# A change to a kernel

A Trainium2 kernel in raw Bass. Each change is traced through the code before it is run; then its result is given, and at the end why.

## The inputs

From the reference program:

~~~python
kernel_name = 'mk_seq_preln_d1_jaxref_r4_762ed8'
~~~

The reference program's inputs, by name, type and shape:

~~~text
L0_attn_x: float32 [8, 512, 256]
L0_attn_fWin: float32 [256, 1160]
L0_attn_fconvw: float32 [4, 1, 640]
L0_attn_fconvb: float32 [640]
L0_attn_fdtb: float32 [8]
L0_attn_fAlog: float32 [8]
L0_attn_fD: float32 [8]
L0_attn_fnormw: float32 [512]
L0_attn_fWout: float32 [512, 256]
L0_attn_bWin: float32 [256, 1160]
L0_attn_bconvw: float32 [4, 1, 640]
L0_attn_bconvb: float32 [640]
L0_attn_bdtb: float32 [8]
L0_attn_bAlog: float32 [8]
L0_attn_bD: float32 [8]
L0_attn_bnormw: float32 [512]
L0_attn_bWout: float32 [512, 256]
L0_attn_Wo: float32 [512, 256]
L0_attn_bo: float32 [256]
L0_ffn_W: float32 [256, 256]
L0_ffn_b: float32 [256]
L0_ffn_V_r: float32 [256, 32]
L0_ffn_C: float32 [256, 32]
~~~

## The kernel

This version passes the check below. Parts that the changes do not touch are left out, as marked.

~~~python
from contextlib import ExitStack
import concourse.bass as bass
from concourse import mybir
F32 = mybir.dt.float32
F32R = mybir.dt.float32r
BF16 = mybir.dt.bfloat16
ALU = mybir.AluOpType
ACT = mybir.ActivationFunctionType
P = 128
NB, T, D = 8, 512, 256
DI, NS, NH, HP = 512, 64, 8, 64
KW = 4
DPROJ = 2 * DI + 2 * NS + NH
Q = 128
NC = T // Q
KD = D // P
KI = DI // P
RANK = 32
EPS = 1e-5
A_FLOOR = -105.0
FAR = -32768.0
PIECES = 3
COLS = [2 * DI] + [DI + P * t for t in range(KI)] + [P * t for t in range(KI)]
NCONV = 1 + KI
NT = len(COLS)
ORDER = [list(range(NC)), list(reversed(range(NC)))]
LATER = [slice(Q, T), slice(0, T - Q)]
BC = ["h0", "h1", "p0", "h2", "h3", "p1", "h4", "h5", "p2", "h6", "h7", "p3"]
WEIGHTS = [f"w{n}" for n in range(2 * KI + 1)]
FFN = ["t0", "t1", "f0", "f1", "t2", "t3", "f2", "f3"]
START = (["a0", "a1", "dtm", "dtt"] + WEIGHTS[0:2 * KI] + ["0S"] + WEIGHTS[2 * KI:]
         + ["0bt", "0x0", "0x1", "0ST", "0x2", "0x3", "0g", "0s0", "0s1", "0s2", "1S", "1ST"])
LOOP = (["1bt", "1x0", "1x1", "1x2", "1x3", "1g", "a0", "a1", "1s0", "1s1", "dtm", "0ss", "1s2", "0o0", "dtt", "0o1", "0S"]
        + ["0bt", "0x0", "0x1", "0ST", "0x2", "0x3", "0g", "0s0", "0s1", "1ss", "0s2", "1S", "1o0", "1o1", "1ST"] + FFN)
LAST = ["1bt", "1x0", "1x1", "1x2", "1x3", "1g", "1s0", "1s1", "0ss", "1s2", "0o0", "0o1", "1o0", "1o1"] + FFN
assert len(START) % 2 == 0 and len(LOOP) % 2 == 0
def misc_use(phase, it, name):
    if phase == "start":
        n = START.index(name)
        return n % 2, n // 2
    if phase == "loop":
        n = len(START) + LOOP.index(name)
        return n % 2, it * (len(LOOP) // 2) + n // 2
    n = len(START) + (NB - 1) * len(LOOP) + LAST.index(name)
    return n % 2, n // 2
def build(nc, x, consts, selcol, win, convw, convb, dtb, alog, dskip, normw, woutT, wo, bo, ffT, ffb, vrT, cT, out):
    with ExitStack() as ctx:
        def sb(name, shape, dt=F32):
            return ctx.enter_context(nc.sbuf_tensor(name, shape, dt))
        def sem(name):
            return ctx.enter_context(nc.semaphore(name))
        cst = sb("cst", [P, 4, P])
        ident, upto, since, ones = (cst[:, i, :] for i in range(4))
        tri = [upto, since]
        identb = sb("identb", [P, P], BF16)
        selc = sb("selc", [P, NH])
        sel = sb("sel", [P, NH, P], BF16)
        selp = sb("selp", [P, NH, HP], BF16)
        hide = sb("hide", [P, 2, Q], BF16)
        halves = sb("halves", [P, 16])
        w_hi = sb("w_hi", [P, 2, KD, DPROJ - NH], F32R)
        w_lo = sb("w_lo", [P, 2, KD, DPROJ - NH], F32R)
        wdt_hi = sb("wdt_hi", [P, KD, P], F32R)
        wdt_lo = sb("wdt_lo", [P, KD, P], F32R)
        cw = sb("cw", [P, 2, NCONV, KW])
        cb = sb("cb", [P, 2, NCONV])
        dtb_sb = sb("dtb_sb", [2 * NH, 1])
        arow = sb("arow", [P, 2 * NH])
        abc = sb("abc", [P, NC, 2 * NH])
        dsk = sb("dsk", [P, 2, KI])
        nw = sb("nw", [P, 2, KI])
        wc = sb("wc", [P, 2, KI, D])
        wff = sb("wff", [P, KD, D])
        bo_sb = sb("bo_sb", [P, D])
# ... lines 75 to 84 left out
        NCH = NC * NH
# ... lines 86 to 107 left out
        st_bf = sb("st_bf", [P, 2, T], BF16)
# ... lines 109 to 117 left out
        gm = sb("gm", [P, T])
        lx = sb("lx", [P, 2, T])
        mx = sb("mx", [P, 4, T])
        es = sb("es", [P, 2, T])
        c2 = sb("c2", [P, 2, T])
# ... lines 123 to 128 left out
        NW = DPROJ - NH
# ... lines 130 to 133 left out
        raw_wo = xw[:].rearrange("p c n -> p (c n)")[:, 0:4 * D].rearrange("p (m n) -> p m n", m=4)
        raw_ffT = mx[:].rearrange("p c n -> p (c n)")[:, 0:KD * D].rearrange("p (k n) -> p k n", k=KD)
        raw_vrT = mx[0:RANK, 2, 0:D]
        raw_cT = mx[0:RANK, 2, D:2 * D]
        last_squares = xs[:, 0]
        def banks(name, n):
            return [ctx.enter_context(nc.psum_tensor(f"{name}{i}", [P, T], F32)) for i in range(n)]
        pj, sbk, py, mi = banks("pj", 2), banks("sbk", 2), banks("py", 2), banks("mi", 2)
        def ring(name):
            return [sem(f"{name}_full{i}") for i in range(2)], [sem(f"{name}_free{i}") for i in range(2)]
        pj_full, pj_free = ring("pj")
        sb_full, sb_free = ring("sb")
        py_full, py_free = ring("py")
        mi_full, mi_free = ring("mi")
        (passed, i_loaded, c_loaded, v_loaded, f_loaded, setup_done, wdt_hi_ready, wdt_lo_ready, a_exp, x_loaded,
         ln1_stats, ln1_mv, ln1_ve, ln1_rstd, xn_ready, xnt_hi_ready, xres_ready, na_ready, e_ready, u_ready, ln_ready,
         dt_step, r_ready, fin_step, al_ready, s_ready, wd_ready, w_ready, spc_step, spc_ready, conv_first,
         conv_step, bc_ready, xs_ready, xw_ready, m_ready, c2_ready, hs_ready, yg_ready, sq_step,
         sqsum_ready, ms_ready, rms_ready, ln2_stats, ln2_mv, ln2_ve, ln2_rstd, xn2_ready,
         otb_ready, out_stored) = (sem(n) for n in (
            "passed i_loaded c_loaded v_loaded f_loaded setup_done wdt_hi_ready wdt_lo_ready a_exp x_loaded "
            "ln1_stats ln1_mv ln1_ve ln1_rstd xn_ready xnt_hi_ready xres_ready na_ready e_ready u_ready ln_ready "
            "dt_step r_ready fin_step al_ready s_ready wd_ready w_ready spc_step spc_ready conv_first conv_step bc_ready "
            "xs_ready xw_ready m_ready c2_ready hs_ready yg_ready sq_step sqsum_ready ms_ready rms_ready "
            "ln2_stats ln2_mv ln2_ve ln2_rstd xn2_ready otb_ready out_stored").split())
        last_sq = sem("last_sq")
        w_loaded = [sem("w_loaded_f"), sem("w_loaded_b")]
        w_hi_ready = [sem("w_hi_ready_f"), sem("w_hi_ready_b")]
        w_lo_ready = [sem("w_lo_ready_f"), sem("w_lo_ready_b")]
        cc_loaded = [sem("cc_loaded_f"), sem("cc_loaded_b")]
        def pj_use(b, d, t):
            n = NT * d + t
            return n % 2, b * NT + n // 2
        def sb_use(b, d, name):
            n = len(BC) * d + BC.index(name)
            return n % 2, b * len(BC) + n // 2
        def py_use(b, d, p):
            n = KI * d + p
            return n % 2, b * KI + n // 2
        def alone(eng):
            eng.sem_inc(passed, 1)
        block = ctx.enter_context(nc.Block())
        @block.sync
        def _(sp):
            def load_win(d):
                for k in range(KD):
                    sp.dma_start(raw_w[d][k], win[d][P * k:P * k + P, 0:NW]).then_inc(w_loaded[d], 16)
# ... lines 181 to 206 left out
            def copy_c(b, d):
                sp.wait_ge(bc_ready, 2 * b + d + 1)
                for dst in (cc[0:NS, d, :], cc[NS:P, d, :], cz[0:NS, :]):
                    sp.dma_start(dst, bcm[NS:P, d, :]).then_inc(cc_loaded[d], 16)
            def store(phase, it, b, c):
                bank, used = misc_use(phase, it, f"f{c}")
                sp.wait_ge(mi_free[bank], used + 2)
                alone(sp)
                sp.dma_start(out[b, Q * c:Q * c + Q, :], ot[:, c, :]).then_inc(out_stored, 16)
            def load_x(b):
                sp.wait_ge(xres_ready, b)
                alone(sp)
                sp.dma_start(xin[:], x[b].rearrange("(c p) d -> p c d", p=P)).then_inc(x_loaded, 16)
            copy_c(0, 0)
            copy_c(0, 1)
            def turn(it, more):
                copy_c(it + 1, 0)
                store("loop", it, it, 0)
                store("loop", it, it, 1)
                copy_c(it + 1, 1)
                if more:
                    load_x(it + 2)
                store("loop", it, it, 2)
                store("loop", it, it, 3)
# ... lines 231 to 238 left out
        def _(pe):
            def misc(phase, it, name):
                bank, used = misc_use(phase, it, name)
                pe.wait_ge(mi_free[bank], used + 1)
                return mi[bank], mi_full[bank]
# ... lines 244 to 255 left out
            def norm_transposed(phase, it, b):
                pe.wait_ge(xn_ready, NC * b + NC)
                for k in range(KD):
                    ps, full = misc(phase, it, f"a{k}")
                    for c in range(NC):
                        mm = pe.transpose(ps[:, Q * c:Q * c + Q], xn[:, c, P * k:P * k + P], ident)
                    mm.then_inc(full, 1)
            def released(phase, it, name):
                bank, used = misc_use(phase, it, name)
                pe.wait_ge(mi_free[bank], used + 2)
            def wait_xnt(phase, it):
                for k in range(KD):
                    released(phase, it, f"a{k}")
                alone(pe)
            def three_passes(ps, hi, lo):
                for k in range(KD):
                    pe.matmul(ps[:], hi(k), xnt_hi[:, k, :], start=(k == 0), stop=False)
                    pe.matmul(ps[:], hi(k), xnt_lo[:, k, :], start=False, stop=False)
                    mm = pe.matmul(ps[:], lo(k), xnt_hi[:, k, :], start=False, stop=(k == KD - 1))
                return mm
            def project(b, d, t):
                bank, used = pj_use(b, d, t)
                pe.wait_ge(pj_free[bank], used + 1)
                c0 = COLS[t]
                three_passes(pj[bank], lambda k: w_hi[:, d, k, c0:c0 + P],
                             lambda k: w_lo[:, d, k, c0:c0 + P]).then_inc(pj_full[bank], 1)
            def dt_project(phase, it):
                ps, full = misc(phase, it, "dtm")
                three_passes(ps, lambda k: wdt_hi[:, k, :], lambda k: wdt_lo[:, k, :]).then_inc(full, 1)
            def dt_transposed(phase, it):
                released(phase, it, "dtm")
                alone(pe)
                ps, full = misc(phase, it, "dtt")
                alone(pe)
                for c in range(NC):
                    mm = pe.transpose(ps[:, 2 * NH * c:2 * NH * (c + 1)], dt_t[:, Q * c:Q * c + Q], ident[0:2 * NH, 0:2 * NH])
                mm.then_inc(full, 1)
            def sums(phase, it, b, d):
                pe.wait_ge(al_ready, 2 * b + d + 1)
                ps, full = misc(phase, it, f"{d}S")
                av = al[:, d].rearrange("p c h -> p (c h)")
                pe.matmul(ps[:, 0:NCH], tri[d], av, start=True, stop=True)
                pe.matmul(ps[:, NCH:2 * NCH], ones, av, start=True, stop=True).then_inc(full, 1)
            def s_transposed(phase, it, b, d):
                pe.wait_ge(spc_ready, 2 * b + d + 1)
                ps, full = misc(phase, it, f"{d}ST")
                alone(pe)
                pb = ps[:, 0:T // 2].bitcast(BF16)
                for c in range(NC):
                    mm = pe.transpose(pb[:, Q * c:Q * c + Q], spc[:, c, :], identb[:])
                mm.then_inc(full, 1)
            def spread(b, d, name):
                bank, used = sb_use(b, d, name)
                pe.wait_ge(sb_free[bank], used + 1)
                n = int(name[1])
                if name[0] == "p":
                    mm = pe.matmul(sbk[bank][:, LATER[d]], selp[:, 2 * n:2 * n + 2, :], st_bf[:, d, LATER[d]],
                                   start=True, stop=True)
                else:
                    pe.matmul(sbk[bank][:], sel[:, n, :], st_bf[:, d, :], start=True, stop=False)
                    mm = pe.matmul(sbk[bank][:], identb[:], hide[:, d, :].unsqueeze(1).broadcast_to([P, NC, Q]),
                                   start=False, stop=True)
                mm.then_inc(sb_full[bank], 1)
            def b_tokens(phase, it, d):
                ps, full = misc(phase, it, f"{d}bt")
                for c in range(NC):
                    mm = pe.transpose(ps[:, P * c:P * c + P], bcm[:, d, Q * c:Q * c + Q], ident)
                mm.then_inc(full, 1)
            def x_tokens(phase, it, d, j):
                ps, full = misc(phase, it, f"{d}x{j}")
                c = ORDER[d][j]
                for t in range(KI):
                    mm = pe.transpose(ps[:, P * t:P * t + P], xs[:, d, t, Q * c:Q * c + Q], ident)
                mm.then_inc(full, 1)
            def scores(phase, it, b, d):
                pe.wait_ge(cc_loaded[d], 48 * (b + 1))
                ps, full = misc(phase, it, f"{d}g")
                for c in range(NC):
                    mm = pe.matmul(ps[:, Q * c:Q * c + Q], bcm[:, d, Q * c:Q * c + Q], cz[:, Q * c:Q * c + Q],
                                   start=True, stop=True)
                mm.then_inc(full, 1)
            def state(phase, it, b, d, j):
                u = 2 * b + d
                if j == 0:
                    released(phase, it, f"{d}bt")
                pe.wait_ge(xw_ready, (NC - 1) * u + j + 1)
                ps, full = misc(phase, it, f"{d}s{j}")
                heads = xw[:, j, :].rearrange("p (r e q) -> p e r q", e=2, q=HP)
                for half in range(2):
                    mm = pe.matmul(ps[NS * half:NS * half + NS, 0:DI // 2].rearrange("p (r q) -> p r q", q=HP),
                                   btok[:, ORDER[d][j], :], heads[:, half], start=True, stop=True, skip_group_check=True)
                mm.then_inc(full, 1)
            def outputs(phase, it, b, d, p):
                u = 2 * b + d
                bank, used = py_use(b, d, p)
                pe.wait_ge(py_free[bank], used + 1)
                pe.wait_ge(m_ready, 2 + NH * u + 2 * p + 2)
                for c in range(NC):
                    for half in range(2):
                        h = 2 * p + half
                        pe.matmul(py[bank][HP * half:HP * half + HP, Q * c:Q * c + Q], xdt[:, c, HP * h:HP * h + HP],
                                  mx[:, h % 4, Q * c:Q * c + Q], start=(c == 0), stop=False, skip_group_check=True)
                if p == 0:
                    released(phase, it, f"{d}s{NC - 2}")
# ... lines 360 to 365 left out
            def squares(phase, it, b, d):
                pe.wait_ge(sqsum_ready, 2 * b + d + 1)
                ps, full = misc(phase, it, f"{d}ss")
                for c in range(NC):
                    mm = pe.matmul(ps[:, c:c + 1], sqsum[:, Q * c:Q * c + Q], ones[:, 0:1], start=True, stop=True)
                mm.then_inc(full, 1)
# ... lines 372 to 385 left out
                def mixed(t):
                    pe.wait_ge(yg_ready, KI * (2 * b + 1) + t + 1)
                    for c in range(NC):
                        i, half = c % 2, c // 2
                        mm = pe.matmul(ps[half][:, D * i:D * i + D], yg[:, 1, t, Q * c:Q * c + Q], wc[:, 1, t, :],
                                       start=(t == i == 0), stop=(t == KI - 1), skip_group_check=True)
                        if t == KI - 1 and i == 1:
                            mm.then_inc(full[half], 1)
                def square_sums(t):
                    pe.wait_ge(last_sq, t + 1)
                    for c in range(NC):
                        mm = pe.matmul(pj[bank][:, c:c + 1], last_squares[:, t, Q * c:Q * c + Q], ones[:, 0:1],
                                       start=(t == c == 0), stop=(t == KI - 1), skip_group_check=True)
                    return mm
# ... lines 400 to 404 left out
            def norm2_transposed(phase, it, b, c):
                pe.wait_ge(xn2_ready, NC * b + c + 1)
                ps, full = misc(phase, it, f"t{c}")
                for k in range(KD):
                    mm = pe.transpose(ps[:, P * k:P * k + P], xn2[:, c, P * k:P * k + P], ident)
                mm.then_inc(full, 1)
            def feed(phase, it, c):
                released(phase, it, f"t{c}")
                ps, full = misc(phase, it, f"f{c}")
                for k in range(KD):
                    mm = pe.matmul(ps[:, 0:D], xn2t[:, c % 2, k, :], wff[:, k, :], start=(k == 0), stop=(k == KD - 1))
                mm.then_inc(full, 1)
# ... lines 417 to 431 left out
            def reversed_scan(phase, it, b, nxt):
                more = phase == "loop"
                scan_start(phase, it, b, 1)
                scores(phase, it, b, 1)
                spread(b, 1, "p0")
                if more:
                    norm_transposed(phase, it, nxt)
                spread(b, 1, "h2")
                state(phase, it, b, 1, 0)
                spread(b, 1, "h3")
                state(phase, it, b, 1, 1)
                if more:
                    wait_xnt(phase, it)
                    dt_project(phase, it)
                    project(nxt, 0, 0)
                squares(phase, it, b, 0)
                spread(b, 1, "p1")
                spread(b, 1, "h4")
                state(phase, it, b, 1, 2)
                mix(phase, it, b, 0, 0)
                if more:
                    project(nxt, 0, 1)
                outputs(phase, it, b, 1, 0)
                if more:
                    project(nxt, 0, 2)
                    dt_transposed(phase, it)
                spread(b, 1, "h5")
                spread(b, 1, "p2")
                mix(phase, it, b, 0, 1)
                if more:
                    project(nxt, 0, 3)
                spread(b, 1, "h6")
                spread(b, 1, "h7")
                outputs(phase, it, b, 1, 1)
                spread(b, 1, "p3")
                if more:
                    project(nxt, 0, 4)
                outputs(phase, it, b, 1, 2)
                outputs(phase, it, b, 1, 3)
                if more:
                    project(nxt, 0, 5)
                    project(nxt, 0, 6)
                    sums(phase, it, nxt, 0)
                    project(nxt, 0, 7)
            def forward_scan(phase, it, b, last):
                more = phase == "loop"
                scan_start(phase, it, b, 0)
                project(b, 1, 0)
                scores(phase, it, b, 0)
                spread(b, 0, "p0")
                spread(b, 0, "h2")
                state(phase, it, b, 0, 0)
                spread(b, 0, "h3")
                state(phase, it, b, 0, 1)
                project(b, 1, 1)
                if more:
                    squares(phase, it, last, 1)
                spread(b, 0, "p1")
                spread(b, 0, "h4")
                state(phase, it, b, 0, 2)
                sums(phase, it, b, 1)
                if more:
                    mix(phase, it, last, 1, 0)
                outputs(phase, it, b, 0, 0)
                project(b, 1, 2)
                spread(b, 0, "h5")
                spread(b, 0, "p2")
                if more:
                    mix(phase, it, last, 1, 1)
                spread(b, 0, "h6")
                spread(b, 0, "h7")
                outputs(phase, it, b, 0, 1)
                s_transposed(phase, it, b, 1)
                outputs(phase, it, b, 0, 2)
                spread(b, 0, "p3")
                if more:
                    norm2_transposed(phase, it, last, 0)
                    norm2_transposed(phase, it, last, 1)
                project(b, 1, 3)
                if more:
                    feed(phase, it, 0)
                    feed(phase, it, 1)
                project(b, 1, 4)
                if more:
                    norm2_transposed(phase, it, last, 2)
                    norm2_transposed(phase, it, last, 3)
                outputs(phase, it, b, 0, 3)
                project(b, 1, 5)
                if more:
                    feed(phase, it, 2)
                    feed(phase, it, 3)
                project(b, 1, 6)
                project(b, 1, 7)
                released(phase, it, "1ST")
# ... lines 526 to 560 left out
        def _(act):
            def misc(phase, it, name):
                bank, used = misc_use(phase, it, name)
                act.wait_ge(mi_full[bank], used + 1)
                return mi[bank], mi_free[bank]
            def split_high(d):
                act.wait_ge(w_loaded[d], 16 * KD)
                for k in range(KD):
                    nc.scalar.activation(w_hi[:, d, k, :], raw_w[d][k], ACT.Copy).then_inc(w_hi_ready[d], 1)
            def split_dt_high():
                act.wait_ge(c_loaded, 16 * 3)
                act.wait_ge(setup_done, 1)
                nc.scalar.activation(wdt_hi[:], wdt, ACT.Copy).then_inc(wdt_hi_ready, 1)
                act.wait_ge(v_loaded, 16 * 8)
                nc.scalar.activation(arow[:], arow[:], ACT.Exp).then_inc(a_exp, 1)
            def fold_weights(uses):
                for n in uses:
                    d, t = divmod(n, KI)
                    ps, free = misc("start", 0, f"w{n}")
                    nc.scalar.activation(wc[:, d, t, :], ps[:, 0:D], ACT.Copy, scale=nw[:, d, t:t + 1]).then_inc(free, 1)
            def norm_high(phase, it):
                for k in range(KD):
                    ps, _ = misc(phase, it, f"a{k}")
                    nc.scalar.activation(xnt_hi[:, k, :], ps[:], ACT.Copy).then_inc(xnt_hi_ready, 1)
            def dt_bias(phase, it):
                if phase == "loop":
                    act.wait_ge(out_stored, 16 * NC * it + 1)
                ps, free = misc(phase, it, "dtm")
                nc.scalar.activation(dt_t, ps[0:2 * NH, :], ACT.Identity, bias=dtb_sb[:, 0:1]).then_inc(free, 1)
            def soft_exp(b):
                act.wait_ge(na_ready, b + 1)
                nc.scalar.activation(e[:], na[:], ACT.Exp).then_inc(e_ready, 1)
            def soft_log(b):
                act.wait_ge(u_ready, b + 1)
                nc.scalar.activation(lnu[:], u1[:], ACT.Ln).then_inc(ln_ready, 1)
            def s_pieces(phase, it, d):
                ps, free = misc(phase, it, f"{d}ST")
                nc.scalar.activation(st_bf[:, d, :], ps[:, 0:T // 2].bitcast(BF16), ACT.Copy).then_inc(free, 1)
            def conv_start(b, d, t):
                bank, used = pj_use(b, d, t)
                u = 2 * b + d
                if t == 0 and not (isinstance(b, int) and b == d == 0):
                    act.wait_ge(xs_ready, KI * u)
                act.wait_ge(pj_full[bank], used + 1)
                nc.scalar.activation(xc[:, t, :], pj[bank][:], ACT.Identity, bias=cb[:, d, t:t + 1],
                                     scale=cw[:, d, t, KW - 1:KW]).then_inc(conv_first, 1)
            def conv_end(b, d, t):
                bank, used = pj_use(b, d, t)
                if t == 0 and not (isinstance(b, int) and b == 0):
                    act.wait_ge(yg_ready, KI * (2 * b + d - 1))
                act.wait_ge(pj_free[bank], used + 2)
                dst, ready = (bcm[:, d, :], bc_ready) if t == 0 else (xs[:, d, t - 1, :], xs_ready)
                nc.scalar.activation(dst, xc[:, t, :], ACT.Silu).then_inc(ready, 1)
            def gate(b, d, t):
                bank, used = pj_use(b, d, t)
                act.wait_ge(pj_full[bank], used + 1)
                nc.scalar.activation(sz[:, d, t - NCONV, :], pj[bank][:], ACT.Silu).then_inc(pj_free[bank], 1)
            def decays(b, d):
                act.wait_ge(wd_ready, 2 * b + d + 1)
                nc.scalar.activation(w_end[:, d], wd[:, d], ACT.Exp)
                nc.scalar.activation(e_end[:, d], s_all[:, d, 1].rearrange("p c h -> p (c h)"), ACT.Exp).then_inc(w_ready, 1)
            def spread(b, d, name):
                u = 2 * b + d
                bank, used = sb_use(b, d, name)
                n = int(name[1])
                act.wait_ge(sb_full[bank], used + 1)
                if name[0] == "h":
                    act.wait_ge(m_ready, NH * u + n + 1)
                    for c in range(NC):
                        o = c * NH + n
                        i = nc.scalar.activation(lx[:, n % 2, Q * c:Q * c + Q], sbk[bank][:, Q * c:Q * c + Q], ACT.Exp,
                                                 bias=neg_s[:, d, o:o + 1])
                    i.then_inc(sb_free[bank], 1)
                else:
                    act.wait_ge(c2_ready, KI * u + n + 1)
                    nc.scalar.activation(es[:, n % 2, LATER[d]], sbk[bank][:, LATER[d]], ACT.Exp).then_inc(sb_free[bank], 1)
            def b_tokens(phase, it, d):
                ps, free = misc(phase, it, f"{d}bt")
                src = ps[:].rearrange("p (c n) -> p c n", c=NC)[:, :, 0:NS]
                nc.scalar.activation(btok[:], src, ACT.Copy).then_inc(free, 1)
            def norm2(phase, it, c):
                ps, free = misc(phase, it, f"t{c}")
                nc.scalar.activation(xn2t[:, c % 2], ps[:, 0:D].rearrange("p (k n) -> p k n", k=KD), ACT.Copy).then_inc(free, 1)
            def spreads(b, d, *names):
                for name in names:
                    spread(b, d, name)
            def conv_ends(b, d, *tiles):
                for t in tiles:
                    conv_end(b, d, t)
            def gates(b, d, *tiles):
                for t in tiles:
                    gate(b, d, t)
# ... lines 653 to 661 left out
            def reversed_scan(phase, it, b, nxt):
                more = phase == "loop"
                scan_start(phase, it, b, 1)
                spreads(b, 1, "p0", "h2", "h3")
                if more:
                    dt_bias(phase, it)
                    conv_start(nxt, 0, 0)
                spreads(b, 1, "p1", "h4")
                if more:
                    conv_start(nxt, 0, 1)
                    conv_start(nxt, 0, 2)
                    soft_exp(nxt)
                spreads(b, 1, "h5", "p2")
                if more:
                    conv_start(nxt, 0, 3)
                spreads(b, 1, "h6", "h7", "p3")
                if more:
                    soft_log(nxt)
                    conv_start(nxt, 0, 4)
                    conv_ends(nxt, 0, 0, 1, 2, 3, 4)
                    gates(nxt, 0, 5, 6, 7)
            def forward_scan(phase, it, b):
                more = phase == "loop"
                scan_start(phase, it, b, 0)
                spreads(b, 0, "p0", "h2", "h3")
                conv_start(b, 1, 0)
                spreads(b, 0, "p1", "h4")
                conv_start(b, 1, 1)
                conv_start(b, 1, 2)
                spreads(b, 0, "h5", "p2", "h6", "h7")
                s_pieces(phase, it, 1)
                spreads(b, 0, "p3")
                if more:
                    norm2(phase, it, 0)
                    norm2(phase, it, 1)
                conv_start(b, 1, 3)
                conv_ends(b, 1, 0, 1, 2)
                conv_start(b, 1, 4)
                if more:
                    norm2(phase, it, 2)
                    norm2(phase, it, 3)
                conv_ends(b, 1, 3, 4)
                gates(b, 1, 5, 6, 7)
# ... lines 705 to 707 left out
            conv_start(0, 0, 0)
            dt_bias("start", 0)
            conv_start(0, 0, 1)
            soft_exp(0)
            conv_start(0, 0, 2)
            soft_log(0)
            fold_weights([0, 1])
            conv_start(0, 0, 3)
            fold_weights([2, 3])
            conv_start(0, 0, 4)
            conv_ends(0, 0, 0, 1, 2)
            fold_weights([4, 5, 6, 7])
            split_high(1)
            conv_ends(0, 0, 3, 4)
            gates(0, 0, 5, 6, 7)
            forward_scan("start", 0, 0)
            with act.Fori(0, NB - 1) as it:
                reversed_scan("loop", it, it, it + 1)
                forward_scan("loop", it, it + 1)
            reversed_scan("last", 0, NB - 1, None)
            for t in range(KI):
                act.wait_ge(yg_ready, KI * (2 * NB - 1) + t + 1)
                nc.scalar.activation(last_squares[:, t, :], yg[:, 1, t, :], ACT.Square).then_inc(last_sq, 1)
            for c in range(NC):
                norm2("last", 0, c)
        @block.vector
        def _(dve):
            for s in (*pj_free, *sb_free, *py_free, *mi_free):
                dve.sem_inc(s, 1)
            for s in (m_ready, c2_ready):
                dve.sem_inc(s, 2)
            dve.sem_inc(out_stored, 1)
            def misc(phase, it, name):
                bank, used = misc_use(phase, it, name)
                dve.wait_ge(mi_full[bank], used + 1)
                return mi[bank], mi_free[bank]
            def setup():
                dve.memset(wdt[:, :, 2 * NH:P], 0.0)
                dve.memset(halves[:], -0.5).then_inc(setup_done, 1)
            def zeros():
                dve.memset(spc[:], 0.0)
                dve.memset(cz[NS:P, :], 0.0)
                dve.memset(hst[:], 0.0).then_inc(setup_done, 1)
            def selectors():
                dve.wait_ge(i_loaded, 16)
                dve.wait_ge(c_loaded, 16 * 3)
                dve.tensor_copy(identb[:], ident)
                for d in range(2):
                    dve.tensor_scalar(hide[:, d, :], tri[d], -FAR, FAR, ALU.mult, ALU.add)
                dve.tensor_copy(sel[:], selc[:].unsqueeze(2).broadcast_to([P, NH, P]))
                dve.tensor_copy(selp[:], selc[:].unsqueeze(2).broadcast_to([P, NH, HP]))
            def split_low(d):
                for k in range(KD):
                    dve.wait_ge(w_hi_ready[d], k + 1)
                    dve.tensor_tensor(w_lo[:, d, k, :], raw_w[d][k], w_hi[:, d, k, :].bitcast(F32),
                                      ALU.subtract).then_inc(w_lo_ready[d], 1)
            def split_dt_low():
                dve.wait_ge(wdt_hi_ready, 1)
                dve.tensor_tensor(wdt_lo[:], wdt, wdt_hi[:].bitcast(F32), ALU.subtract).then_inc(wdt_lo_ready, 1)
                dve.wait_ge(a_exp, 1)
                dve.tensor_scalar(abc[:], arow[:].unsqueeze(1).broadcast_to([P, NC, 2 * NH]), -1.0, None,
                                  ALU.mult)
            def fold_ffn():
                ps, free = misc("start", 0, f"w{2 * KI}")
                dve.tensor_tensor(wff[:], ps[:].rearrange("p (k n) -> p k n", k=KD), raw_ffT, ALU.add).then_inc(free, 1)
            def norm_stats(src, st, mv, stats, aggr, b):
                for c in range(NC):
                    dve.bn_stats(st[:, c, :], src[:, c, :]).then_inc(stats, 1)
                for c in range(NC):
                    dve.wait_ge(stats, NC * b + c + 1)
                    alone(dve)
                    dve.bn_aggr(mv[:, c, :], st[:, c, :]).then_inc(aggr, 1)
            def norm_scale(dst, src, mv, rstd, ready):
                for c in range(NC):
                    dve.tensor_scalar(dst[:, c, :], src[:, c, :], mv[:, c, 0:1], rstd[:, c:c + 1],
                                      ALU.subtract, ALU.mult).then_inc(ready, 1)
            def norm1_stats(b):
                dve.wait_ge(x_loaded, 16 * (b + 1))
                norm_stats(xin, st1, mv1, ln1_stats, ln1_mv, b)
            def norm1_scale(b):
                dve.wait_ge(ln1_rstd, b + 1)
                norm_scale(xn, xin, mv1, rstd1, xn_ready)
            def norm_low(phase, it, b):
                for k in range(KD):
                    ps, free = misc(phase, it, f"a{k}")
                    dve.wait_ge(xnt_hi_ready, KD * b + k + 1)
                    dve.tensor_tensor(xnt_lo[:, k, :], ps[:], xnt_hi[:, k, :].bitcast(F32), ALU.subtract).then_inc(free, 1)
            def soft_in(phase, it, b):
                ps, free = misc(phase, it, "dtt")
                dve.tensor_copy(v[:].rearrange("p c n -> p (c n)"), ps[:, 0:2 * NCH]).then_inc(free, 1)
                bank, used = misc_use(phase, it, "dtt")
                dve.wait_ge(free, used + 2)
                dve.scalar_tensor_tensor(na[:], v[:], -1.0, v[:], ALU.mult, ALU.min).then_inc(na_ready, 1)
            def soft_mid(b):
                dve.wait_ge(e_ready, b + 1)
                dve.tensor_scalar(u1[:], e[:], 1.0, None, ALU.add).then_inc(u_ready, 1)
                dve.wait_ge(u_ready, b + 1)
                dve.tensor_scalar(du[:], u1[:], -1.0, None, ALU.add).then_inc(dt_step, 1)
                dve.wait_ge(dt_step, 5 * b + 1)
                dve.scalar_tensor_tensor(dd[:], du[:], 0.0, du[:], ALU.is_equal, ALU.add).then_inc(dt_step, 1)
                dve.wait_ge(dt_step, 5 * b + 2)
                dve.reciprocal(rq[:], dd[:]).then_inc(dt_step, 1)
            def soft_out(b):
                dve.wait_ge(ln_ready, b + 1)
                dve.wait_ge(dt_step, 5 * b + 3)
                dve.tensor_tensor(r1[:], lnu[:], rq[:], ALU.mult).then_inc(dt_step, 1)
                dve.wait_ge(dt_step, 5 * b + 4)
                dve.scalar_tensor_tensor(r2[:], du[:], 0.0, r1[:], ALU.is_equal, ALU.add).then_inc(dt_step, 1)
                dve.wait_ge(dt_step, 5 * b + 5)
                dve.tensor_tensor(r3[:], r2[:], e[:], ALU.mult).then_inc(r_ready, 1)
            def dt_values(b, d):
                u = 2 * b + d
                cols = slice(NH * d, NH * d + NH)
                dve.wait_ge(r_ready, b + 1)
                dve.scalar_tensor_tensor(dt[:, d], v[:, :, cols], 0.0, r3[:, :, cols], ALU.max, ALU.add).then_inc(fin_step, 1)
                dve.wait_ge(fin_step, 2 * u + 1)
                dve.tensor_tensor(adt[:, d], dt[:, d], abc[:, :, cols], ALU.mult).then_inc(fin_step, 1)
                dve.wait_ge(fin_step, 2 * u + 2)
                dve.tensor_scalar(al[:, d], adt[:, d], A_FLOOR, None, ALU.max).then_inc(al_ready, 1)
            def s_values(phase, it, b, d):
                ps, free = misc(phase, it, f"{d}S")
                _, used = misc_use(phase, it, f"{d}S")
                dve.tensor_copy(s_all[:, d].rearrange("p s c h -> p (s c h)"), ps[:, 0:2 * NCH]).then_inc(free, 1)
                dve.wait_ge(free, used + 2)
                s, end = (s_all[:, d, i].rearrange("p c h -> p (c h)") for i in range(2))
                dve.tensor_scalar(neg_s[:, d], s, -1.0, None, ALU.mult).then_inc(s_ready, 1)
                dve.tensor_tensor(wd[:, d], end, s, ALU.subtract).then_inc(wd_ready, 1)
            def conv(b, d, t):
# ... lines 836 to 838 left out
                for s in range(1, KW):
                    to = slice(s, T) if d == 0 else slice(0, T - s)
                    of = slice(0, T - s) if d == 0 else slice(s, T)
                    if s > 1:
                        dve.wait_ge(conv_step, (KW - 2) * (NCONV * u + t) + s - 1)
                    i = dve.scalar_tensor_tensor(xc[:, t, to], pj[bank][:, of], cw[:, d, t, KW - 1 - s:KW - s],
                                                 xc[:, t, to], ALU.mult, ALU.add)
                    i.then_inc(pj_free[bank] if s == KW - 1 else conv_step, 1)
            def x_tokens(phase, it, d, j):
                ps, free = misc(phase, it, f"{d}x{j}")
                c = ORDER[d][j]
                dve.tensor_tensor(xdt[:, c, :].rearrange("p (h q) -> p h q", h=NH), ps[:].rearrange("p (h q) -> p h q", h=NH),
                                  dt[:, d, c, :].unsqueeze(2).broadcast_to([P, NH, HP]), ALU.mult).then_inc(free, 1)
            def scores(phase, it, b, d):
                ps, free = misc(phase, it, f"{d}g")
                dve.tensor_copy(gm[:], ps[:]).then_inc(free, 1)
            def weights(phase, it, b, d, h):
                u = 2 * b + d
                if h == 0:
                    bank, used = misc_use(phase, it, f"{d}g")
                    dve.wait_ge(mi_free[bank], used + 2)
                bank, used = sb_use(b, d, f"h{h}")
                dve.wait_ge(sb_free[bank], used + 2)
                dve.tensor_tensor(mx[:, h % 4, :], lx[:, h % 2, :], gm[:], ALU.mult).then_inc(m_ready, 1)
            def state(phase, it, b, d, j):
                u = 2 * b + d
                ps, free = misc(phase, it, f"{d}s{j}")
                if j:
                    dve.wait_ge(hs_ready, (NC - 2) * u + j)
                view = ps[:, 0:DI // 2].rearrange("p (r q) -> p r q", q=HP)
                for half in range(2):
                    lanes, cols = slice(HP * half, HP * half + HP), slice(HP * half, HP * half + HP)
                    if j == 0:
                        i = dve.tensor_copy(hst[lanes, j, :, cols], view[lanes])
                    else:
                        i = dve.tensor_tensor(hst[lanes, j, :, cols], view[lanes], hs[lanes, :, cols], ALU.add)
                i.then_inc(free, 1)
            def outputs(b, d, p):
                u = 2 * b + d
                bank, used = py_use(b, d, p)
                dve.wait_ge(py_full[bank], used + 1)
                dve.scalar_tensor_tensor(yg[:, d, p, :], xs[:, d, p, :], dsk[:, d, p:p + 1], py[bank][:], ALU.mult,
                                         ALU.add).then_inc(py_free[bank], 1)
            def gate(b, d, p):
                bank, used = py_use(b, d, p)
                dve.wait_ge(py_free[bank], used + 2)
                dve.tensor_tensor(yg[:, d, p, :], yg[:, d, p, :], sz[:, d, p, :], ALU.mult).then_inc(yg_ready, 1)
            def squares(phase, it, d):
                ps, free = misc(phase, it, f"{d}ss")
                dve.tensor_copy(ss[:, d, :], ps[:, 0:NC]).then_inc(free, 1)
            def mix(phase, it, b, d, half):
# ... lines 890 to 893 left out
                for i in range(2):
                    c = 2 * half + i
                    mm = dve.scalar_tensor_tensor(xres[:, c, :], ps[:, D * i:D * i + D], rms[:, d, c:c + 1], xres[:, c, :],
                                                  ALU.mult, ALU.add)
                mm.then_inc(free, 1)
            def norm2_stats(phase, it, b):
                for half in range(2):
                    bank, used = misc_use(phase, it, f"1o{half}")
                    dve.wait_ge(mi_free[bank], used + 2)
                norm_stats(xres, st2, mv2, ln2_stats, ln2_mv, b)
            def norm2_scale(b):
                dve.wait_ge(ln2_rstd, b + 1)
                norm_scale(xn2, xres, mv2, rstd2, xn2_ready)
            def feed(phase, it, b, c):
                ps, free = misc(phase, it, f"f{c}")
                if c == 0:
                    dve.wait_ge(otb_ready, b + 1)
                dve.tensor_tensor(ot[:, c, :], ps[:, 0:D], ot[:, c, :], ALU.add).then_inc(free, 1)
            def tokens(phase, it, d, *chunks):
                for j in chunks:
                    x_tokens(phase, it, d, j)
            def reversed_scan(phase, it, b, nxt):
                more = phase == "loop"
                def w(*heads):
                    for h in heads:
                        weights(phase, it, b, 1, h)
                if more:
                    norm1_stats(nxt)
                tokens(phase, it, 1, 0, 1, 2)
                if more:
                    norm1_scale(nxt)
                tokens(phase, it, 1, 3)
                scores(phase, it, b, 1)
                w(0)
                if more:
                    norm_low(phase, it, nxt)
                w(1)
                state(phase, it, b, 1, 0)
                w(2)
                state(phase, it, b, 1, 1)
                squares(phase, it, 0)
                w(3)
                state(phase, it, b, 1, 2)
                if more:
                    conv(nxt, 0, 0)
                mix(phase, it, b, 0, 0)
                if more:
                    conv(nxt, 0, 1)
                outputs(b, 1, 0)
                if more:
                    soft_in(phase, it, nxt)
                else:
                    gate(b, 1, 0)
                w(4)
                if more:
                    conv(nxt, 0, 2)
                mix(phase, it, b, 0, 1)
                w(5)
                if more:
                    conv(nxt, 0, 3)
                outputs(b, 1, 1)
                if not more:
                    gate(b, 1, 1)
                if more:
                    soft_mid(nxt)
                w(6, 7)
                outputs(b, 1, 2)
                if more:
                    conv(nxt, 0, 4)
                    soft_out(nxt)
                    dt_values(nxt, 0)
                    s_values(phase, it, nxt, 0)
                else:
                    gate(b, 1, 2)
                outputs(b, 1, 3)
                if not more:
                    gate(b, 1, 3)
            def forward_scan(phase, it, b, last):
                more = phase == "loop"
                def w(*heads):
                    for h in heads:
                        weights(phase, it, b, 0, h)
                tokens(phase, it, 0, *range(NC))
                dt_values(b, 1)
                scores(phase, it, b, 0)
                w(0, 1)
                state(phase, it, b, 0, 0)
                w(2)
                state(phase, it, b, 0, 1)
                if more:
                    squares(phase, it, 1)
                w(3)
                state(phase, it, b, 0, 2)
                conv(b, 1, 0)
                s_values(phase, it, b, 1)
                conv(b, 1, 1)
                if more:
                    mix(phase, it, last, 1, 0)
                outputs(b, 0, 0)
                w(4)
                conv(b, 1, 2)
                if more:
                    mix(phase, it, last, 1, 1)
                w(5)
                if more:
                    norm2_stats(phase, it, last)
                outputs(b, 0, 1)
                if more:
                    norm2_scale(last)
                w(6, 7)
                outputs(b, 0, 2)
                if more:
                    feed(phase, it, last, 0)
                    feed(phase, it, last, 1)
                conv(b, 1, 3)
                outputs(b, 0, 3)
                conv(b, 1, 4)
                if more:
                    feed(phase, it, last, 2)
                    feed(phase, it, last, 3)
# ... lines 1014 to 1049 left out
        def _(pool):
            def keep_x(b):
                pool.wait_ge(x_loaded, 16 * (b + 1))
                pool.tensor_tensor(xres[:], xin[:], bo_sb[:].unsqueeze(1).broadcast_to([P, NC, D]), ALU.add).then_inc(xres_ready, 1)
            def inv_sqrt(src, mid, dst, scale, mid_ready, ready, b):
                alone(pool)
                pool.tensor_scalar(mid, src, scale, EPS, ALU.mult, ALU.add).then_inc(mid_ready, 1)
                pool.wait_ge(mid_ready, b + 1)
                n = mid.shape[-1]
                pool.tensor_tensor(dst, mid, halves[:, 0:n], ALU.pow).then_inc(ready, 1)
            def norm1(b):
                pool.wait_ge(ln1_mv, NC * (b + 1))
                inv_sqrt(mv1[:, :, 1], ve1[:], rstd1[:], 1.0, ln1_ve, ln1_rstd, b)
            def norm2(b):
                pool.wait_ge(ln2_mv, NC * (b + 1))
                inv_sqrt(mv2[:, :, 1], ve2[:], rstd2[:], 1.0, ln2_ve, ln2_rstd, b)
            def root_mean_square(phase, it, b, d):
                bank, used = misc_use(phase, it, f"{d}ss")
                pool.wait_ge(mi_free[bank], used + 2)
                inv_sqrt(ss[:, d, :], ms[:, d, :], rms[:, d, :], 1.0 / DI, ms_ready, rms_ready, 2 * b + d)
# ... lines 1070 to 1085 left out
            def decayed_x(phase, it, b, d, j):
# ... lines 1087 to 1093 left out
                pool.tensor_tensor(xw[:, j, :].rearrange(hq, h=NH), xdt[:, c, :].rearrange(hq, h=NH),
                                   w_end[:, d, o:o + NH].unsqueeze(2).broadcast_to([P, NH, HP]), ALU.mult).then_inc(xw_ready, 1)
            def decayed_c(b, d, p):
                bank, used = sb_use(b, d, f"p{p}")
                pool.wait_ge(sb_free[bank], used + 2)
                if p >= 2:
                    bank, used = py_use(b, d, p - 2)
                    pool.wait_ge(py_full[bank], used + 1)
                pool.tensor_tensor(c2[:, p % 2, LATER[d]], cc[:, d, LATER[d]], es[:, p % 2, LATER[d]], ALU.mult).then_inc(c2_ready, 1)
            def decayed_state(phase, it, b, d, j):
                bank, used = misc_use(phase, it, f"{d}s{j - 1}")
                pool.wait_ge(mi_free[bank], used + 2)
                o = ORDER[d][j] * NH
                pool.tensor_tensor(hs[:].rearrange("p r (e q) -> p (r e) q", e=2),
                                   hst[:, j - 1].rearrange("p r (e q) -> p (r e) q", e=2),
                                   e_end[:, d, o:o + NH].unsqueeze(2).broadcast_to([P, NH, HP]), ALU.mult).then_inc(hs_ready, 1)
            def gate(b, d, p):
                bank, used = py_use(b, d, p)
                pool.wait_ge(py_free[bank], used + 2)
                pool.tensor_tensor(yg[:, d, p, :], yg[:, d, p, :], sz[:, d, p, :], ALU.mult).then_inc(yg_ready, 1)
            def squares(b, d, tiles):
                u = 2 * b + d
                n = 2 * KI - 2
                for t in tiles:
# ... lines 1118 to 1120 left out
                    to = sqsum if t == 0 else sq
                    pool.tensor_tensor(to[:], yg[:, d, t, :], yg[:, d, t, :], ALU.mult).then_inc(sq_step, 1)
                    if t:
                        pool.wait_ge(sq_step, n * u + 2 * t)
                        i = pool.tensor_tensor(sqsum[:], sqsum[:], sq[:], ALU.add)
                        i.then_inc(sqsum_ready if t == KI - 1 else sq_step, 1)
            def result_bias(phase, it, b):
                bank, used = misc_use(phase, it, "1o1")
                pool.wait_ge(mi_free[bank], used + 2)
                pool.wait_ge(out_stored, 16 * NC * b + 1)
                pool.tensor_tensor(ot[:], xres[:], ffb_sb[:].unsqueeze(1).broadcast_to([P, NC, D]), ALU.add).then_inc(otb_ready, 1)
            def scan_start(phase, it, b, d):
                for j in range(NC - 1):
                    decayed_x(phase, it, b, d, j)
                decayed_state(phase, it, b, d, 1)
                decayed_c(b, d, 0)
                decayed_state(phase, it, b, d, 2)
            def reversed_scan(phase, it, b, nxt):
                more = phase == "loop"
                if more:
                    norm1(nxt)
                squares(b, 0, [3])
                scan_start(phase, it, b, 1)
                root_mean_square(phase, it, b, 0)
                decayed_c(b, 1, 1)
                if not more:
                    decayed_c(b, 1, 2)
                    decayed_c(b, 1, 3)
                    return
                gate(b, 1, 0)
                decayed_c(b, 1, 2)
                squares(b, 1, [0])
                gate(b, 1, 1)
                decayed_c(b, 1, 3)
                squares(b, 1, [1])
                gate(b, 1, 2)
                pieces(nxt, 0)
                squares(b, 1, [2])
                gate(b, 1, 3)
                squares(b, 1, [3])
            def forward_scan(phase, it, b, last):
                more = phase == "loop"
                scan_start(phase, it, b, 0)
                if more:
                    root_mean_square(phase, it, last, 1)
                decayed_c(b, 0, 1)
                pieces(b, 1)
                gate(b, 0, 0)
                decayed_c(b, 0, 2)
                if more:
                    norm2(last)
                    result_bias(phase, it, last)
                gate(b, 0, 1)
                decayed_c(b, 0, 3)
                if more:
                    pool.wait_ge(xn2_ready, NC * (last + 1))
                    pool.wait_ge(otb_ready, last + 1)
                    keep_x(b)
                squares(b, 0, [0, 1])
                gate(b, 0, 2)
                squares(b, 0, [2])
                gate(b, 0, 3)
# ... lines 1183 to 1199 left out
_DIRS = ("f", "b")
_OUT = ((NB, T, D), "float32")
def _arrays(inputs):
    import numpy as np
    def get(name):
        return np.ascontiguousarray(inputs["L0_" + name])
# ... lines 1206 to 1229 left out
def kernel(**inputs):
# ... lines 1231 to 1235 left out
    ap = {k[3:]: nc.dram_tensor(k, v.shape, mybir.dt.from_np(v.dtype), kind="ExternalInput").ap() for k, v in arrays.items()}
    out = nc.dram_tensor("out", _OUT[0], mybir.dt.from_np(np.dtype(_OUT[1])), kind="ExternalOutput").ap()
    def both(name):
        return [ap[s + name] for s in _DIRS]
# ... lines 1240 to 1244 left out
~~~

## The check

Each version is built for the chip and then run in the instruction-level simulator with its race detector on. The run must end, and the outputs must be finite and agree with the reference within bounds. A version can fail by a data race, a semaphore race, a deadlock, NaN or inf, wrong values, a read of memory that it has not written, or a refusal by the build. The simulator fills memory that was never written with NaN and refuses most reads of bytes that still belong to an earlier tile.

## Change 1, to the kernel above

~~~diff
--- before.py
+++ after.py
@@ -18,7 +18,6 @@
 RANK = 32
 EPS = 1e-5
 A_FLOOR = -105.0
-FAR = -32768.0
 PIECES = 3
 COLS = [2 * DI] + [DI + P * t for t in range(KI)] + [P * t for t in range(KI)]
 NCONV = 1 + KI
@@ -56,7 +55,6 @@
         selc = sb("selc", [P, NH])
         sel = sb("sel", [P, NH, P], BF16)
         selp = sb("selp", [P, NH, HP], BF16)
-        hide = sb("hide", [P, 2, Q], BF16)
         halves = sb("halves", [P, 16])
         w_hi = sb("w_hi", [P, 2, KD, DPROJ - NH], F32R)
         w_lo = sb("w_lo", [P, 2, KD, DPROJ - NH], F32R)
@@ -312,9 +310,7 @@
                     mm = pe.matmul(sbk[bank][:, LATER[d]], selp[:, 2 * n:2 * n + 2, :], st_bf[:, d, LATER[d]],
                                    start=True, stop=True)
                 else:
-                    pe.matmul(sbk[bank][:], sel[:, n, :], st_bf[:, d, :], start=True, stop=False)
-                    mm = pe.matmul(sbk[bank][:], identb[:], hide[:, d, :].unsqueeze(1).broadcast_to([P, NC, Q]),
-                                   start=False, stop=True)
+                    mm = pe.matmul(sbk[bank][:], sel[:, n, :], st_bf[:, d, :], start=True, stop=True)
                 mm.then_inc(sb_full[bank], 1)
             def b_tokens(phase, it, d):
                 ps, full = misc(phase, it, f"{d}bt")
@@ -752,8 +748,6 @@
                 dve.wait_ge(i_loaded, 16)
                 dve.wait_ge(c_loaded, 16 * 3)
                 dve.tensor_copy(identb[:], ident)
-                for d in range(2):
-                    dve.tensor_scalar(hide[:, d, :], tri[d], -FAR, FAR, ALU.mult, ALU.add)
                 dve.tensor_copy(sel[:], selc[:].unsqueeze(2).broadcast_to([P, NH, P]))
                 dve.tensor_copy(selp[:], selc[:].unsqueeze(2).broadcast_to([P, NH, HP]))
             def split_low(d):
@@ -851,7 +845,9 @@
                                   dt[:, d, c, :].unsqueeze(2).broadcast_to([P, NH, HP]), ALU.mult).then_inc(free, 1)
             def scores(phase, it, b, d):
                 ps, free = misc(phase, it, f"{d}g")
-                dve.tensor_copy(gm[:], ps[:]).then_inc(free, 1)
+                masked = tri[d].unsqueeze(1).broadcast_to([P, NC, Q])
+                dve.tensor_tensor(gm[:].rearrange("p (c q) -> p c q", c=NC), ps[:].rearrange("p (c q) -> p c q", c=NC),
+                                  masked, ALU.mult).then_inc(free, 1)
             def weights(phase, it, b, d, h):
                 u = 2 * b + d
                 if h == 0:
@@ -859,7 +855,7 @@
                     dve.wait_ge(mi_free[bank], used + 2)
                 bank, used = sb_use(b, d, f"h{h}")
                 dve.wait_ge(sb_free[bank], used + 2)
-                dve.tensor_tensor(mx[:, h % 4, :], lx[:, h % 2, :], gm[:], ALU.mult).then_inc(m_ready, 1)
+                dve.scalar_tensor_tensor(mx[:, h % 4, :], lx[:, h % 2, :], 1.0, gm[:], ALU.min, ALU.mult).then_inc(m_ready, 1)
             def state(phase, it, b, d, j):
                 u = 2 * b + d
                 ps, free = misc(phase, it, f"{d}s{j}")
~~~

### Trace

1. The diff, hunk by hunk.
 - `FAR` is removed; it is a Python constant used to build `hide`.
 - `hide` ([P, 2, Q] BF16, 512 bytes per partition) is removed from SBUF.
 - PE `spread`, head branch: two matmuls into `sbk[bank]` become one with `start=True, stop=True`; `sb_full[bank]` still gets one increment.
 - DVE `selectors`: the two `tensor_scalar` writes of `hide` are removed.
 - DVE `scores`: the copy of PSUM `ps` to `gm` becomes a product of `ps` with `tri[d]` broadcast over NC chunks; same increment of `mi_free`.
 - DVE `weights`: `tensor_tensor` mult becomes `scalar_tensor_tensor`, min with 1.0, then mult by `gm`; same `m_ready` increment.

2. Leftover names. `FAR` appears in the printed code only in `selectors`, and `hide` only in its allocation, in `selectors` and in `spread`. All are removed. The left-out stretches 75 to 133 hold allocations, and a further use there cannot be seen. SBUF shrinks by 512 bytes, so space cannot be the fault.

3. PE `spread` for "h" names. `pe.wait_ge(sb_free[bank], used + 1)` precedes the single matmul `sel[:, n, :]` by `st_bf[:, d, :]`, 512 fp32 columns, which is one bank. `start=True` overwrites the whole bank, so nothing stale is added. `mm` is bound before `mm.then_inc(sb_full[bank], 1)`. For b=0, d=0: h0 is n=0, bank 0, used 0; h1 is n=1, bank 1, used 0; p0 is n=2, bank 0, used 1. One increment per use, as before. For d=1, h0 is n=12, bank 0, used 6; the counts still fit.

4. Is a wait lost with the removed matmul? PE read `identb` and `hide` in that matmul. `identb` is also read by `s_transposed`, which comes before any spread needing `st_bf`. `sel` and `selp` are still written by `selectors` after `identb`. No wait was removed from the printed code; the signal that `selectors` ended lies in left-out lines. If that signal were an increment on the `hide` instruction, the diff would show it; the removed lines carry no `then_inc`.

5. What does the mask do now? Before, the bias added to the masked positions was `tri * 32768 - 32768`, that is 0 where tri is 1 and -32768 elsewhere, so exp gave 0 there. Now ACT computes `exp(s_t - s_s)` on all pairs with `bias=neg_s[:, d, o:o + 1]`. On kept pairs (t after s in scan order) the exponent is at most 0. On hidden pairs it is a positive sum of up to 127 steps of |al|, with al down to -105.

6. Can that exp be infinite? `A_FLOOR = -105.0` bounds each al from below, so the exponent could reach thousands in principle. Finite or infinite, what comes next: `min(lx, 1.0)`. min(inf, 1.0) is 1.0, then times `gm`, which is 0 on hidden pairs, gives 0. So the final `mx` is finite. The remaining question is whether inf in `lx` itself counts as "NaN or inf turns up on the way".

7. Size of the exponent for actual inputs. al = dt * A, where A = -exp(alog) and dt = softplus(v). The inputs come from `setup_inputs`, not printed. In a Mamba-2 style block, dt bias values are often such that dt lies in 0.001 to 0.1 and A in -1 to -16, or alog is log of 1..8. With dt about 0.7 (bias 0) and A of -1, 127 steps sum to 89, near the fp32 exp limit of 88.7. With heads of larger A the sum goes well above it. The floor of -105 in the passing code and the mask through a bias rather than a product show that overflow was considered by the author. So an infinite `lx` on hidden pairs is plausible.

8. Does an infinite intermediate fail the check? The stated check is that outputs must be finite and agree; a version fails by "NaN or inf". The simulator fills unwritten memory with NaN, so detection of a non-finite may be tied to reading NaN. Whether ACT output of inf is refused by the simulator is not stated. The Trainium skill says +Inf into exp gives +Inf as a special result, and does not say inf is an error. The `min` with 1.0 is plainly placed to absorb inf; it is exact on hidden pairs. On kept pairs exponents are at most 0 up to rounding, so min with 1.0 alters only rounding over 1, for instance exp of a tiny positive residue from the three bf16 pieces.

9. Are the orders of s pieces still right? `st_bf` holds pieces of s, in bf16, summed by the `sel` selection in fp32. The diagonal gives s minus s, near 0 within the piece rounding. Unchanged by the diff, apart from the clamp.

10. Is the mask orientation right? Rows (partitions) of `gm` are the s token within a chunk: `pe.matmul(ps[:, Q*c:...], bcm[:, d, ...], cz[...])` gives out[s, t] with s on partitions. `hide[:, d, :]` was applied with lhsT `identb`, so out[p, q] = hide[p, q] = 0 where tri[d][p, q] is 1. The product with `tri[d]` on [p, q] zeroes the same positions. The broadcast over chunks matches `hide.unsqueeze(1).broadcast_to([P, NC, Q])`. Orientation holds for both d.

11. Operand legality in `scores`. in0 is PSUM `ps[:]` viewed [P, 4, 128], in1 is SBUF `cst` with middle step 0: one PSUM input only, as the Trainium skill's PSUM page allows at most one. `ident, upto, since, ones = (cst[:, i, :] ...)` are already APs, as used in `tri[d]` by `tensor_scalar` and matmul; `.unsqueeze(1).broadcast_to` is used on APs elsewhere. gm is fp32 SBUF. `cst` is loaded; `selectors` waited `i_loaded` 16 and `c_loaded` 48 on DVE, earlier in the DVE queue, so the read follows the load if `cst` is under these semaphores. It was read as `tri[d]` under the same waits by the removed line.

12. Does `scores` have WAR trouble on `gm`? The next write of `gm` comes after DVE's wait on `mi_full` for the scores, which PE raises only after its `outputs` have waited `m_ready` for all `weights` of the earlier direction, as before. `weights` at h=0 still waits `mi_free[bank] >= used + 2`, met by the new instruction's `then_inc(free, 1)`. The count is unchanged.

13. Operand legality in `weights`. `scalar_tensor_tensor(out, in0, 1.0, in1, ALU.min, ALU.mult)` has the form used in `soft_in` with an immediate, and `ALU.min` occurs there as op1. lx and gm are both SBUF fp32 starting at partition 0, so the Trainium skill's vector page quadrant rule is kept. WAW on `mx[:, h % 4, :]` and the waits are unchanged.

14. NaN paths. inf minus inf arises only if s itself is infinite; s sums at most 128 terms of at least -105, about -13440, finite. PE sums pieces finite. `gm` at hidden pairs is finite times 0 = 0 as scores are finite. Then min(inf,1)*0 = 0. No NaN in `mx`.

15. Weighing. Synchronisation, shapes and masks close. The riskiest new access is the unmasked exponent in `lx`, closed for values by `1.0, gm[:], ALU.min, ALU.mult`. What stays open is whether an overflow to inf in the ACT instruction is itself reported; if anything fails first, it would be E. The forecast is a pass, with that doubt.

Verdict before the run: it passes the check (chance of passing: 71 in 100).

### Result

The version produced NaN or inf.

~~~text
NonfiniteError: dt.float32@sbk1_set:[[512, 128], [1, 128]]_acted has 3018 nonfinite elements, 18.42041015625%
~~~

## Trying a fix

Steps 5 to 8 found it: `sbk1_set` with `_acted` is the head `Exp` on one 128-column chunk, and its 3018 nonfinite elements (18.42%) fit hidden pairs overflowing before `min` runs. This repair clamps the exponent before `Exp`, without restoring `hide`.

~~~diff
--- before.py
+++ after.py
@@ -156,4 +156,5 @@
             "ln2_stats ln2_mv ln2_ve ln2_rstd xn2_ready otb_ready out_stored").split())
         last_sq = sem("last_sq")
+        lx_step = sem("lx_step")
         w_loaded = [sem("w_loaded_f"), sem("w_loaded_b")]
         w_hi_ready = [sem("w_hi_ready_f"), sem("w_hi_ready_b")]
@@ -624,8 +625,9 @@
                     act.wait_ge(m_ready, NH * u + n + 1)
                     for c in range(NC):
-                        o = c * NH + n
-                        i = nc.scalar.activation(lx[:, n % 2, Q * c:Q * c + Q], sbk[bank][:, Q * c:Q * c + Q], ACT.Exp,
-                                                 bias=neg_s[:, d, o:o + 1])
-                    i.then_inc(sb_free[bank], 1)
+                        i = nc.scalar.activation(lx[:, n % 2, Q * c:Q * c + Q], sbk[bank][:, Q * c:Q * c + Q], ACT.Relu,
+                                                 bias=s_all[:, d, 0, c, n:n + 1], scale=-1.0)
+                    i.then_inc(lx_step, 1)
+                    act.wait_ge(lx_step, NH * u + n + 1)
+                    nc.scalar.activation(lx[:, n % 2, :], lx[:, n % 2, :], ACT.Exp, scale=-1.0).then_inc(sb_free[bank], 1)
                 else:
                     act.wait_ge(c2_ready, KI * u + n + 1)
~~~

`Relu` of s minus the spread value is nonnegative, so `Exp` with scale -1.0 stays within 0 and 1; kept pairs keep their values and hidden ones are zeroed by `gm`. `lx_step` rises once per head, matching `NH * u + n + 1`, and `sb_free` keeps its count. The new `s_all` read ends before `weights` lets DVE go on to overwrite it. The risks are the unseen layout of `s_all` and left-out waits; both look small. Chance of passing: 86 in 100.

The patched version passed the check.

The run confirms that bounding the exponent before `Exp` closes the fault, and the simulator accepted the `lx_step` order; the patched version was not run on a chip. It is a cure: the hidden pairs no longer overflow, and `hide` stays out. It gives up the single ScalarE pass per head, now four `Relu` and one `Exp`. The `min` with 1.0 is left redundant. That ScalarE waits for `s_all` to be written before the new read rests on lines left out; the run accepted it. The try cites step 8 as having found the fault, but that step left the refusal "not stated".

## Why change 1 failed

The rule that decides the case is the check's own: NaN or inf is a failure beside wrong values, and the message shows that it covers an activation's result, whatever a later VectorE `min` and a zero in `gm` would make of it. Before the change, the matmul on `hide` added `FAR` to the hidden positions in PSUM, so that `ACT.Exp` never met a large positive exponent there.

On a chip, by ordinary fp32 arithmetic, min(inf, 1) times 0 is 0, so likely only the checker objects; not run.

The trace in hindsight. Step 8 went wrong. It asked whether an infinite `lx` is refused, answered that this is "not stated", and speculated that "detection of a non-finite may be tied to reading NaN". The check names NaN or inf as a failure of its own, in words that the step itself quoted.

Steps 6 and 7 had found the overflow, with step 7 calling it "plausible", but step 15 took the clamp as closing it for values and kept the report of an inf only as a doubt beside a forecast of a pass. The size needed no guess about inputs to be a serious risk: `A_FLOOR = -105.0` lets a single step exceed 88.7, and step 5 itself counted up to 127 steps. How large the steps are in the drawn inputs is not printed, so certainty was not available, but the weight should have gone to a failure by NaN or inf. The finiteness argument of step 14 concerns `mx`, not `lx`. Steps 3, 10, 11, 12 and 13, on synchronisation, mask orientation and operands, hold.

To carry over. When a mask moves from before an exponential to after it, bound the unmasked exponent against the fp32 limit near 88.7: in this check an infinite activation result fails even if a later min and a zero would absorb it.
